# A change to a kernel

A Trainium2 kernel in Tile for eight cores. Each change is traced through the code before it is run; then its result is given, and at the end why.

## The inputs

From the reference program:

~~~python
kernel_name = 'mk_adaln_d1_jaxref_r4_c55e5d'
_drawn_inputs = setup_float32
def setup_float32(seed: int=0):
    np.random.seed(seed)
    _w = jnp.asarray
    def _L0_attn_setup():
        import jax, jax.numpy as jnp
        import numpy as np
        B, T = (4, 512)
        D_MODEL = 256
        N_HEADS = 8
        HEAD_DIM = 64
        KV_LRANK = 64
        def _orthogonalize_per_head(w):
            chunks = w.reshape(N_HEADS, HEAD_DIM, D_MODEL)
            def ns(m):
                A = m @ m.T
                Bm = 1.5 * jnp.eye(HEAD_DIM, dtype=m.dtype) - 0.5 * A
                return Bm @ m
            return jax.vmap(ns)(chunks).reshape(w.shape)
        key = jax.random.key(0)
        ks = jax.random.split(key, 6)
        def lin(k, out_dim, in_dim):
            bound = 1.0 / np.sqrt(in_dim)
            return jax.random.uniform(k, (out_dim, in_dim), jnp.float32, -bound, bound)
        Wq = _orthogonalize_per_head(lin(ks[0], N_HEADS * HEAD_DIM, D_MODEL))
        return {'x': jax.random.normal(ks[1], (B, T, D_MODEL), jnp.float32), 'Wq': Wq, 'Wkv_down': lin(ks[2], KV_LRANK, D_MODEL), 'Wk_up': lin(ks[3], N_HEADS * HEAD_DIM, KV_LRANK), 'Wv_up': lin(ks[4], N_HEADS * HEAD_DIM, KV_LRANK), 'Wo': lin(ks[5], D_MODEL, N_HEADS * HEAD_DIM)}
    _L0_attn_in = _L0_attn_setup()
    def _L0_ffn_setup():
        import jax, jax.numpy as jnp
        import numpy as np
        R = 64
        key = jax.random.key(0)
        k1, k2, k3 = jax.random.split(key, 3)
        B, S, D_IN, D_OUT = (8, 1024, 256, 256)
        x = jax.random.normal(k1, (B, S, D_IN), dtype=jnp.float32)
        weight = jax.random.normal(k2, (D_OUT, D_IN), dtype=jnp.float32) * (1.0 / np.sqrt(D_IN))
        disha = jax.random.normal(k3, (R, D_OUT), dtype=jnp.float32) * 0.01
        return {'x': x, 'weight': weight, 'disha': disha}
    _L0_ffn_in = _L0_ffn_setup()
    _L0_c = _w((lambda *s: np.random.randn(*s).astype(np.float32) * 0.05)(16, 256))
    _L0_wmod = _w((lambda *s: np.random.randn(*s).astype(np.float32) * 0.05)(256, 6 * 256) * 256 ** (-0.5))
    _d = {'L0_attn_x': _L0_attn_in['x'], 'L0_attn_Wq': _L0_attn_in['Wq'], 'L0_attn_Wkv_down': _L0_attn_in['Wkv_down'], 'L0_attn_Wk_up': _L0_attn_in['Wk_up'], 'L0_attn_Wv_up': _L0_attn_in['Wv_up'], 'L0_attn_Wo': _L0_attn_in['Wo'], 'L0_ffn_weight': _L0_ffn_in['weight'], 'L0_ffn_disha': _L0_ffn_in['disha'], 'L0_c': _L0_c, 'L0_wmod': _L0_wmod}
    _x0 = _d['L0_attn_x']
    _d['L0_attn_x'] = jax.random.normal(jax.random.fold_in(jax.random.key(0), 1), (16, 1024, 256), dtype=_x0.dtype)
    del _x0
    return _d
def setup_float32(seed=0):
    import zlib
    import numpy as np
    out = dict(_drawn_inputs(seed))
    spreads = {}
    factors = {'L0_attn_Wq': 8.0,
     'L0_attn_Wkv_down': 8.0,
     'L0_attn_Wk_up': 8.0,
     'L0_attn_Wv_up': 8.0,
     'L0_attn_Wo': 8.0,
     'L0_ffn_weight': 5.997,
     'L0_ffn_disha': 37.496}
    for name, (base, spread) in spreads.items():
        noise = np.random.default_rng([zlib.crc32(name.encode()), seed]).standard_normal(out[name].shape)
        drawn = base * np.exp(spread * noise) if base else spread * noise
        out[name] = jnp.asarray(drawn.astype(out[name].dtype))
    for name, factor in factors.items():
        out[name] = (out[name] * factor).astype(out[name].dtype)
    return out
def setup_inputs():
    return {k: jnp.asarray(v).astype(jnp.bfloat16) for k, v in setup_float32(0).items()}
~~~

## The kernel

This version passes the check below.

~~~python
import concourse.tile as tile
from concourse import bass, mybir
from concourse.libnrt import (
    PhysicalAddress,
    get_dma_mask_from_physical,
    logical_to_physical_core_id,
)
from concourse.masks import make_identity
F32 = mybir.dt.float32
F16 = mybir.dt.float16
BF = mybir.dt.bfloat16
ACT = mybir.ActivationFunctionType
ALU = mybir.AluOpType
AX = mybir.AxisListType
ENG = mybir.EngineType
N_B = 2
EPS = 1e-5
def input_shard_spec():
    eight = ("core_a", "core_b", "hbm")
    return {
        "L0_attn_x": (eight, None, None),
        "L0_c": (eight, None),
    }
def kernel(tc, ins, outs):
    nc = tc.nc
    x = ins["L0_attn_x"]
    out = outs[0]
    with (
        tc.sbuf_pool(name="const", bufs=1) as const,
        tc.sbuf_pool(name="work", bufs=2) as work,
        tc.psum_pool(name="mx", bufs=2) as mxp,
        tc.psum_pool(name="sp", bufs=1) as sp,
        tc.psum_pool(name="acc", bufs=2) as accp,
    ):
        _body(tc, nc, ins, x, out, const, work, mxp, sp, accp)
def _body(tc, nc, ins, x, out, const, work, mxp, sp, accp):
    V, S, G, T = nc.vector, nc.scalar, nc.gpsimd, nc.tensor
    def ring():
        return mxp.tile([128, 2, 512], F32, tag="mx", name="mx")
    def acc(shape, dt=F32):
        return accp.tile(shape, dt, tag="acc", name="acc")
    xs = [const.tile([128, 4, 256], BF, name=f"x_{f}") for f in range(4)]
    def load_x(f):
        b, qh = divmod(f, 2)
        nc.sync.dma_start(
            xs[f][:],
            x[b, qh * 512 : (qh + 1) * 512, :].rearrange("(p t) d -> p t d", t=4),
        )
    cT = const.tile([128, 2, N_B], BF, name="cT")
    with nc.allow_non_contiguous_dma(reason="512 values of c, transposed"):
        for b in range(N_B):
            nc.scalar.dma_start(
                cT[:, :, b], ins["L0_c"][b, :].rearrange("(k p) -> p k", p=128)
            )
    S.preload_act_table_set("natural_log_exp_and_others")
    load_x(0)
    load_x(1)
    wd = const.tile([64, 256], BF, name="wd")
    nc.sync.dma_start(wd[:], ins["L0_attn_Wkv_down"][:, :])
    wmod = const.tile([128, 2, 1536], BF, name="wmod")
    wmod_v = ins["L0_wmod"].rearrange("(k p) n -> p k n", p=128)
    nc.sync.dma_start(wmod[:, :, 0:512], wmod_v[:, :, 0:512])
    wq = const.tile([128, 4, 256], BF, name="wq")
    nc.sync.dma_start(wq[:], ins["L0_attn_Wq"].rearrange("(k p) n -> p k n", p=128))
    wk = const.tile([128, 4, 64], BF, name="wk")
    nc.sync.dma_start(wk[:], ins["L0_attn_Wk_up"].rearrange("(k p) n -> p k n", p=128))
    load_x(2)
    load_x(3)
    nc.sync.dma_start(wmod[:, :, 512:1536], wmod_v[:, :, 512:1536])
    wo = const.tile([128, 2, 512], BF, name="wo")
    nc.sync.dma_start(wo[:], ins["L0_attn_Wo"].rearrange("(k p) n -> p k n", p=128))
    wv = const.tile([128, 4, 64], BF, name="wv")
    nc.sync.dma_start(wv[:], ins["L0_attn_Wv_up"].rearrange("(k p) n -> p k n", p=128))
    wf = const.tile([128, 2, 256], BF, name="wf")
    nc.sync.dma_start(wf[:], ins["L0_ffn_weight"].rearrange("(k p) n -> p k n", p=128))
    dish = const.tile([128, 256], BF, name="dish")
    for i in range(2):
        nc.sync.dma_start(dish[i * 64 : (i + 1) * 64, :], ins["L0_ffn_disha"][:, :])
    idf = const.tile([128, 128], F32, name="idf")
    make_identity(nc, idf[:])
    id16 = const.tile([128, 128], F16, name="id16")
    G.tensor_copy(id16[:], idf[:])
    idb = const.tile([128, 128], BF, name="idb")
    G.tensor_copy(idb[:], idf[:])
    ones = const.tile([128, 128], F16, name="ones")
    G.memset(ones[:], 0.0)
    G.memset(ones[0:1, :], 16.0)
    G.memset(ones[64:65, :], 16.0)
    N_M = 3
    mrow = []
    m16 = []
    for i in range(N_M):
        t = const.tile([128, 512], F16, name=f"mrow{i}")
        G.memset(t[:], 0.0)
        mrow.append(t)
        t = const.tile([128, 32], F16, name=f"m16_{i}")
        G.memset(t[:], 0.0)
        m16.append(t)
    def stats(src, mv, k):
        st = work.tile([128, 6], F32, tag="bnst", name="bnst", bufs=4)
        V.bn_stats(st[:], src)
        V.bn_aggr(mv[:, k, :], st[:])
    def rstd_of(mv, rs, ks):
        ln = work.tile([128, 8], F32, tag="lnv", name="lnv")
        S.activation(ln[:, ks], mv[:, ks, 1], ACT.Ln, bias=eps_t[:, 0:1])
        S.activation(rs[:, ks], ln[:, ks], ACT.Exp, scale=-0.5)
    eps_t = const.tile([128, 1], F32, name="eps_t")
    V.memset(eps_t[:], EPS)
    xn = [None, None]
    lnst = {}
    def ln1_stats(b, half):
        if half == 0:
            mv = work.tile([128, 8, 2], F32, tag="mv1", name="mv1")
            rs = work.tile([128, 8], F32, tag="rs1", name="rs1")
            nb = work.tile([128, 8], F32, tag="nb1", name="nb1")
            lnst[b] = mv, rs, nb
            xn[b] = work.tile([128, 8, 256], F16, tag="xn", name="xn", bufs=1)
        mv, rs, nb = lnst[b]
        for k in range(half * 4, half * 4 + 4):
            stats(xs[b * 2 + half][:, k % 4, :], mv, k)
        ks = slice(half * 4, half * 4 + 4)
        rstd_of(mv, rs, ks)
        V.scalar_tensor_tensor(
            nb[:, ks], mv[:, ks, 0], -1.0, rs[:, ks], ALU.mult, ALU.mult
        )
    def ln1_norm(b, half, on_act):
        mv, rs, nb = lnst[b]
        for i in range(4):
            k = half * 4 + i
            src = xs[b * 2 + half][:, i, :]
            if i in on_act:
                S.activation(
                    xn[b][:, k, :], src, ACT.Identity,
                    scale=rs[:, k : k + 1], bias=nb[:, k : k + 1],
                )
            else:
                V.tensor_scalar(
                    xn[b][:, k, :], src, mv[:, k, 0:1], rs[:, k : k + 1],
                    ALU.subtract, ALU.mult,
                )
    sil = const.tile([128, 2, N_B], F32, name="sil")
    sil_b = const.tile([128, 3, 2, N_B], BF, name="sil_b")
    modT = const.tile([128, 4, 2, N_B], F32, name="modT")
    gate = const.tile([128, 2, N_B, 256], F32, name="gate")
    def silu_c():
        cf = work.tile([128, 2, N_B], F32, tag="cf", name="cf", bufs=1)
        V.tensor_copy(cf[:], cT[:])
        e = work.tile([128, 2, N_B], F32, tag="ce", name="ce", bufs=1)
        V.tensor_scalar_max(e[:], cf[:], -80.0)
        S.activation(e[:], e[:], ACT.Exp, scale=-1.0)
        V.tensor_scalar_add(e[:], e[:], 1.0)
        V.reciprocal(e[:], e[:])
        V.tensor_mul(sil[:], cf[:], e[:])
        rem = work.tile([128, 2, N_B], F32, tag="crem", name="crem", bufs=1)
        V.tensor_copy(sil_b[:, 0], sil[:])
        V.tensor_sub(rem[:], sil[:], sil_b[:, 0])
        V.tensor_copy(sil_b[:, 1], rem[:])
        V.tensor_sub(rem[:], rem[:], sil_b[:, 1])
        V.tensor_copy(sil_b[:, 2], rem[:])
        G.tensor_copy(rep[:], sil_b[:].unsqueeze(4).to_broadcast([128, 3, 2, N_B, 128]))
    rep = work.tile([128, 3, 2, N_B, 128], BF, tag="x1b", name="silrep", bufs=1)
    def modulation_T(js):
        ps = acc([128, 2, 2, N_B])
        for i, j in enumerate(js):
            blk = (0, 1, 3, 4)[j]
            for c in range(2):
                n = 0
                for k in range(2):
                    for s in range(2):
                        T.matmul(
                            ps[:, i, c, :],
                            lhsT=wmod[:, k, blk * 256 + c * 128 : blk * 256 + (c + 1) * 128],
                            rhs=sil_b[:, s, k, :],
                            start=n == 0, stop=n == 3,
                        )
                        n += 1
        for i, j in enumerate(js):
            V.tensor_scalar_add(modT[:, j], ps[:, i], float(j % 2))
    def gates(b):
        ps = acc([128, 2, 256])
        for j, blk in enumerate((2, 5)):
            n = 0
            for k in range(2):
                for s in range(3):
                    T.matmul(
                        ps[:, j, :], lhsT=rep[:, s, k, b, :],
                        rhs=wmod[:, k, blk * 256 : (blk + 1) * 256],
                        start=n == 0, stop=n == 5,
                    )
                    n += 1
        g = work.tile([128, 2, 256], F32, tag="x1T", name="graw", bufs=1)
        S.copy(g[:], ps[:])
        pos = work.tile([128, 2, 256], F32, tag="oT", name="gpos")
        neg = work.tile([128, 2, 256], F32, tag="oT", name="gneg")
        G.tensor_scalar_max(pos[:], g[:], 0.25)
        G.tensor_scalar_min(neg[:], g[:], -0.25)
        G.tensor_scalar(g[:], g[:], 0.0, None, ALU.is_ge)
        G.tensor_sub(pos[:], pos[:], neg[:])
        G.tensor_mul(pos[:], pos[:], g[:])
        G.tensor_add(gate[:, :, b, :], pos[:], neg[:])
    wdT = const.tile([128, 2, 128], F16, name="wdT")
    A = const.tile([128, 2, 4, 2, 64], F16, name="A")
    Bg = [const.tile([128, 4, 256], F16, name=f"Bg{b}") for b in range(N_B)]
    sbrow = [const.tile([128, 256], F32, name=f"sbrow{b}") for b in range(N_B)]
    avg = const.tile([128, 128], F32, name="avg")
    G.memset(avg[:], 1.0 / 256.0)
    W2g = [const.tile([128, 2, 256], F16, name=f"W2g{b}") for b in range(N_B)]
    def weights_q():
        ps = acc([128, 2, 64], BF)
        for k in range(2):
            T.transpose(ps[:, k, :], wd[:, k * 128 : (k + 1) * 128], idb[0:64, 0:64])
        for i in range(2):
            S.copy(wdT[:, :, i * 64 : (i + 1) * 64], ps[:])
        pa = ring()
        for h in range(2):
            for c in range(2):
                for p in range(4):
                    T.matmul(
                        pa[:, h, c * 256 + p * 64 : c * 256 + (p + 1) * 64],
                        lhsT=wq[h * 64 : (h + 1) * 64, p, c * 128 : (c + 1) * 128],
                        rhs=wk[h * 64 : (h + 1) * 64, p, :],
                        start=True, stop=True,
                    )
        for h in range(2):
            S.mul(
                A[:, :, :, h, :],
                pa[:, h, :].rearrange("d (c p r) -> d c p r", c=2, p=4),
                0.125,
            )
    woT = const.tile([128, 4, 256], BF, name="woT")
    W2 = const.tile([128, 2, 256], F32, name="W2")
    Bw = {}
    def w_oT(half):
        ps = acc([128, 2, 256], BF)
        for j in range(2):
            for o in range(2):
                T.transpose(
                    ps[:, j, o * 128 : (o + 1) * 128],
                    wo[:, o, (half * 2 + j) * 128 : (half * 2 + j + 1) * 128],
                    idb[:],
                )
        S.copy(woT[:, half * 2 : half * 2 + 2, :], ps[:])
    def w_2():
        ps = acc([128, 2, 256], BF)
        for c in range(2):
            for o in range(2):
                T.transpose(
                    ps[:, c, o * 128 : (o + 1) * 128],
                    wf[:, o, c * 128 : (c + 1) * 128], idb[:],
                )
        S.copy(W2[:], ps[:])
        G.tensor_tensor(
            W2[:], W2[:], dish[:].unsqueeze(1).to_broadcast([128, 2, 256]), ALU.add
        )
    def w_B(half):
        if half == 0:
            Bw[0] = const.tile([128, 4, 256], F16, name="Bw")
        pb = acc([128, 2, 256])
        for j in range(2):
            p = half * 2 + j
            for h in range(2):
                hs = slice(h * 64, (h + 1) * 64)
                T.matmul(
                    pb[hs, j, :],
                    lhsT=wv[hs, p, :], rhs=woT[hs, p, :], start=True, stop=True,
                )
        S.copy(Bw[0][:, half * 2 : half * 2 + 2, :], pb[:])
    def w_Bg(b):
        for half in range(2):
            hs = slice(half * 2, half * 2 + 2)
            G.tensor_tensor(
                Bg[b][:, hs], Bw[0][:, hs],
                gate[:, 0, b, :].unsqueeze(1).to_broadcast([128, 2, 256]), ALU.mult,
            )
    wg_ = {}
    def w_f0(b):
        wg = work.tile([128, 2, 256], F32, tag="x1h", name="wg", bufs=1)
        wg_[b] = wg
        G.tensor_tensor(
            wg[:], W2[:],
            gate[:, 1, b, :].unsqueeze(1).to_broadcast([128, 2, 256]), ALU.mult,
        )
        w16 = work.tile([128, 2, 256], F16, tag="w16", name="w16", bufs=1)
        G.tensor_copy(w16[:], wg[:])
        rep2 = work.tile([128, 2, 128], F16, tag="sbrep", name="sbrep", bufs=1)
        G.tensor_copy(rep2[:], modT[:, 2, :, b].unsqueeze(2).to_broadcast([128, 2, 128]))
        for c in range(2):
            G.tensor_scalar(
                wg[:, c, :], wg[:, c, :], modT[:, 3, c, b : b + 1], None, ALU.mult
            )
        wg_[b] = wg, w16, rep2
    def w_f1(b):
        wg, w16, rep2 = wg_[b]
        ps = acc([128, 2, 256])
        for c in range(2):
            T.matmul(
                ps[:, 0, :], lhsT=rep2[:, c, :], rhs=w16[:, c, :],
                start=c == 0, stop=c == 1,
            )
        for c in range(2):
            T.matmul(
                ps[:, 1, :], lhsT=avg[:], rhs=wg[:, c, :], start=c == 0, stop=c == 1
            )
        S.copy(sbrow[b][:], ps[:, 0, :])
        cm = work.tile([128, 256], F32, tag="cm", name="cm", bufs=1)
        S.copy(cm[:], ps[:, 1, :])
        G.tensor_tensor(
            W2g[b][:], wg[:], cm[:].unsqueeze(1).to_broadcast([128, 2, 256]), ALU.subtract
        )
    hT, latd, lat16, latn = {}, {}, {}, {}
    def prep_hT(b, half):
        if half == 0:
            hT[b] = work.tile([128, 2, 1024], F16, tag="hT", name="hT")
        ps = acc([128, 2, 512], F16)
        for c in range(2):
            for k in range(4):
                T.transpose(
                    ps[:, c, k * 128 : (k + 1) * 128],
                    xn[b][:, half * 4 + k, c * 128 : (c + 1) * 128], id16[:],
                )
        for c in range(2):
            o = hT[b][:, c, half * 512 : (half + 1) * 512]
            if c == 0:
                V.tensor_scalar(
                    o, ps[:, c], modT[:, 1, c, b : b + 1], modT[:, 0, c, b : b + 1],
                    ALU.mult, ALU.add,
                )
            else:
                S.activation(
                    o, ps[:, c], ACT.Identity,
                    scale=modT[:, 1, c, b : b + 1], bias=modT[:, 0, c, b : b + 1],
                )
    lf = {}
    def prep_lat(b, th):
        if th == 0:
            lat16[b] = work.tile([128, 1024], F16, tag="lat16", name="lat16")
            lf[b] = work.tile([128, 1024], F32, tag="x1", name="lf")
        sl = slice(th * 512, (th + 1) * 512)
        ps = acc([128, 512])
        for c in range(2):
            T.matmul(
                ps[:], lhsT=wdT[:, c, :], rhs=hT[b][:, c, sl], start=c == 0, stop=c == 1
            )
        if b == 0:
            V.tensor_scalar_mul(lat16[b][:, sl], ps[:], 1.0 / 16.0)
        else:
            S.mul(lat16[b][:, sl], ps[:], 1.0 / 16.0)
        S.copy(lf[b][:, sl], ps[:])
    def prep_diff(b):
        d = work.tile([128, 1024], F16, tag="latd", name="latd")
        latd[b] = d
        eff = work.tile([128, 128], F32, tag="eff", name="eff", bufs=1)
        for c in range(8):
            sl = slice(c * 128, (c + 1) * 128)
            if c == 0:
                G.tensor_copy(d[:, sl], lf[b][:, sl])
                G.tensor_copy(eff[:], d[:, sl])
                continue
            G.tensor_sub(d[:, sl], lf[b][:, sl], eff[:])
            if c < 7:
                G.tensor_add(eff[:], eff[:], d[:, sl])
    def prep_latn(b):
        ln = work.tile([128, 8, 65], F16, tag="latn", name="latn")
        latn[b] = ln
        ps = acc([128, 8, 64])
        for k in range(8):
            for c in range(2):
                T.matmul(
                    ps[:, k, :], lhsT=hT[b][:, c, k * 128 : (k + 1) * 128],
                    rhs=wdT[:, c, 0:64], start=c == 0, stop=c == 1,
                )
        G.memset(ln[:, :, 64:65], 1.0)
        S.copy(ln[:, :, 0:64], ps[:])
    units = [(b, qh, p) for b in range(N_B) for qh in range(2) for p in range(4)]
    NU = len(units)
    qT, mp, P, O = {}, {}, {}, {}
    On = {}
    mt = {}
    HS = (slice(0, 64), slice(64, 128))
    def q_proj(u):
        b, qh, p = units[u]
        ps = acc([128, 512])
        for c in range(2):
            T.matmul(
                ps[:], lhsT=A[:, c, p, :, :].rearrange("d h r -> d (h r)"),
                rhs=hT[b][:, c, qh * 512 : (qh + 1) * 512],
                start=c == 0, stop=c == 1,
            )
        q = work.tile([128, 512], F16, tag="qT", name="qT", bufs=8)
        S.copy(q[:], ps[:])
        qT[u] = q
    def max_mm(u, i, h):
        b, qh, p = units[u]
        t, kh = i // 2, i % 2
        if (u, i) not in mt:
            mt[(u, i)] = mxp.tile([128, 2, 512], F32, tag="mx", name="mx")
        T.matmul(
            mt[(u, i)][:, h, :], lhsT=qT[u][HS[h], t * 128 : (t + 1) * 128],
            rhs=lat16[b][HS[h], kh * 512 : (kh + 1) * 512], start=True, stop=True,
        )
    def max_red(u, i):
        t, kh = i // 2, i % 2
        if i == 0:
            mp[u] = work.tile([128, 2, 2, 4], F32, tag="mp", name="mp", bufs=3)
        V.tensor_reduce(mp[u][:, kh, :, t], mt.pop((u, i))[:], AX.X, ALU.max, negate=True)
    def max_out(u):
        m = m16[u % N_M]
        V.tensor_tensor(
            m[:].rearrange("p (t e) -> p e t", e=8)[:, 0:2],
            mp[u][:, 0], mp[u][:, 1], ALU.min,
        )
        mT = work.tile([128, 32], F16, tag="mT", name="mT", bufs=3)
        V.transpose(mT[:], m[:])
        for h in range(2):
            nc.sync.dma_start(
                mrow[u % N_M][h * 64 : h * 64 + 1, :].rearrange(
                    "o (n i) -> o n i", n=16
                ),
                mT[:].rearrange("(n e) i -> e n i", e=8)[h],
            )
    def m_add(u, h):
        T.matmul(
            sbank[h][:], lhsT=ones[HS[h], :], rhs=mrow[u % N_M][HS[h], :],
            start=True, stop=False, skip_group_check=True,
        )
    sbank = [sp.tile([128, 512], F32, name=f"sbank{h}") for h in range(2)]
    def st_mm(u, c, h):
        b, qh, p = units[u]
        hs = HS[h]
        if c == 0:
            if h == 0:
                P[u] = work.tile([128, 8, 2, 512], F16, tag="P", name="P", bufs=2)
        T.matmul(
            sbank[h][:].rearrange("k (b t i) -> k b t i", b=4, t=4),
            lhsT=latd[b][hs, c * 128 : (c + 1) * 128],
            rhs=qT[u][hs, :].rearrange("r (t b i) -> r b t i", t=4, b=4),
            start=False, stop=True, skip_group_check=True,
        )
    def st_exp(u, c, h):
        S.activation(
            P[u][:, c, h, :].rearrange("k (t b i) -> k b t i", t=4, b=4),
            sbank[h][:].rearrange("k (b t i) -> k b t i", b=4, t=4), ACT.Exp,
        )
    def p_tile(u, ks, c, h, t):
        return P[u][ks, c, h, t * 128 : (t + 1) * 128]
    def av_mm(u, half, ts):
        b, qh, p = units[u]
        if half == 0 and 0 in ts:
            O[u] = [acc([128, 4, 65]) for h in range(2)]
        for t in ts:
            for c in range(8):
                for h in (half, 1 - half):
                    ks = HS[h ^ half]
                    T.matmul(
                        O[u][h][:, t, :], lhsT=p_tile(u, ks, c, h, t),
                        rhs=latn[b][ks, c, :],
                        start=half == 0 and c == 0 and t == 0,
                        stop=half == 1 and c == 7, skip_group_check=True,
                    )
    def av_stream(u, cs):
        b, qh, p = units[u]
        if 0 in cs:
            O[u] = [acc([128, 4, 65]) for h in range(2)]
        for c in cs:
            for h in range(2):
                for t in range(4):
                    T.matmul(
                        O[u][h][:, t, :], lhsT=p_tile(u, slice(0, 128), c, h, t),
                        rhs=latn[b][:, c, :],
                        start=c == 0 and t == 0, stop=c == 7, skip_group_check=True,
                    )
    of_ = {}
    def o_copy(u, h):
        if h == 0:
            of_[u] = work.tile([128, 2, 4, 65], F32, tag="of", name="of")
        S.copy(of_[u][:, h], O[u][h][:])
    def o_norm(u):
        b, qh, p = units[u]
        if p == 0:
            On[(b, qh)] = work.tile([128, 4, 8, 64], F16, tag="On", name="On")
        rc = work.tile([128, 2, 4], F32, tag="rc", name="rc")
        V.reciprocal(rc[:], of_[u][:, :, :, 64])
        for h in range(2):
            G.tensor_tensor(
                On[(b, qh)][:, :, p * 2 + h, :], of_[u][:, h, :, 0:64],
                rc[:, h].unsqueeze(2).to_broadcast([128, 4, 64]), ALU.mult,
            )
    def o_last(u):
        b, qh, p = units[u]
        rc = work.tile([128, 2, 4], F32, tag="rc", name="rc")
        for h in range(2):
            V.reciprocal(rc[:, h], O[u][h][:, :, 64])
            V.tensor_tensor(
                On[(b, qh)][:, :, p * 2 + h, :], O[u][h][:, :, 0:64],
                rc[:, h].unsqueeze(2).to_broadcast([128, 4, 64]), ALU.mult,
            )
    outsb = {}
    gbuf = [const.tile([128, 7, 4, 256], BF, name=f"gbuf{f}") for f in range(4)]
    oT, x1, x1h, x1b, x1T, mv2, rs2 = {}, {}, {}, {}, {}, {}, {}
    def ph_tr(f, tt, on_dve=False):
        b, qh = divmod(f, 2)
        ps = acc([128, 2, 4, 128], F16)
        for j in range(2):
            for p in range(4):
                T.transpose(
                    ps[:, j, p, :],
                    On[(b, qh)][:, tt * 2 + j, p * 2 : p * 2 + 2, :].rearrange(
                        "q h r -> q (h r)"
                    ),
                    id16[:],
                )
        oT[(f, tt)] = work.tile([128, 2, 4, 128], F16, tag="oT", name="oT")
        if on_dve:
            V.tensor_copy(oT[(f, tt)][:], ps[:])
        else:
            S.copy(oT[(f, tt)][:], ps[:])
    def ph_op(f, tt):
        b, qh = divmod(f, 2)
        if tt == 0:
            x1h[f] = work.tile([128, 4, 256], F16, tag="x1h", name="x1h", bufs=1)
            x1b[f] = work.tile([128, 4, 256], F32, tag="x1b", name="x1b", bufs=1)
            mv2[f] = work.tile([128, 8, 2], F32, tag="mv2", name="mv2")
            rs2[f] = work.tile([128, 8], F32, tag="rs2", name="rs2")
        po = acc([128, 2, 256])
        for j in range(2):
            for p in range(4):
                T.matmul(
                    po[:, j, :], lhsT=oT[(f, tt)][:, j, p, :], rhs=Bg[b][:, p, :],
                    start=p == 0, stop=p == 3,
                )
        ts = slice(tt * 2, tt * 2 + 2)
        V.tensor_tensor(x1h[f][:, ts, :], po[:], xs[f][:, ts, :], ALU.add)
        for t in (tt * 2, tt * 2 + 1):
            stats(x1h[f][:, t, :], mv2[f], t)
        G.tensor_tensor(
            x1b[f][:, ts, :], x1h[f][:, ts, :],
            sbrow[b][:].unsqueeze(1).to_broadcast([128, 2, 256]), ALU.add,
        )
    def ph_rs(f, tts):
        for tt in tts:
            rstd_of(mv2[f], rs2[f], slice(tt * 2, tt * 2 + 2))
    def ph_xt(f, tts=(0, 1)):
        n = len(tts)
        ps = acc([128, 2, n * 256], F16)
        for c in range(2):
            for i in range(2 * n):
                T.transpose(
                    ps[:, c, i * 128 : (i + 1) * 128],
                    x1h[f][:, tts[0] * 2 + i, c * 128 : (c + 1) * 128], id16[:],
                )
        if f not in x1T:
            x1T[f] = work.tile([128, 2, 512], F16, tag="x1T", name="x1T", bufs=1)
        S.copy(x1T[f][:, :, tts[0] * 256 : tts[0] * 256 + n * 256], ps[:])
    def ph_ff(f, tt):
        b, qh = divmod(f, 2)
        if tt == 0:
            outsb[f] = work.tile([128, 4, 256], BF, tag="ob", name="ob", bufs=3)
        pf = acc([128, 2, 256])
        for j in range(2):
            t = tt * 2 + j
            for c in range(2):
                T.matmul(
                    pf[:, j, :], lhsT=x1T[f][:, c, t * 128 : (t + 1) * 128],
                    rhs=W2g[b][:, c, :], start=c == 0, stop=c == 1,
                )
        for j in range(2):
            t = tt * 2 + j
            V.scalar_tensor_tensor(
                outsb[f][:, t, :], pf[:, j, :], rs2[f][:, t : t + 1], x1b[f][:, t, :],
                ALU.mult, ALU.add,
            )
    pieces = [(0, 0, 4), (1, 0, 4), (2, 0, 4), (3, 0, 2), (3, 2, 2)]
    def exchange(cc, send_i, store_is):
        def logical(arm, r):
            return logical_to_physical_core_id(
                arm.logical - arm.logical % 8 + r,
                arm.node_id_4 if hasattr(arm, "node_id_4") else 0,
                trn_type="TRN2",
            )
        for arm in tc.SwitchCoreId([ENG.Pool, ENG.SP], n=128):
            me = arm.logical % 8
            if me and send_i is not None:
                f, t0, nt = pieces[send_i]
                dst = logical(arm, 0)
                pa = PhysicalAddress.from_phys(dst, node_id=arm.pa.node_id)
                cc.remote_dma(
                    gbuf[f][:, me - 1, t0 : t0 + nt], outsb[f][:, t0 : t0 + nt],
                    remote_sem=cc.sems[send_i], pid=pa.pnc, routing_id=pa.rid,
                    dma_engine_mask=get_dma_mask_from_physical(arm.pa.phys, dst),
                )
            if not me:
                if send_i == 0:
                    cc.wait_entry_barrier(synchronizes=[gbuf[0][:]])
                for i in store_is:
                    f, t0, nt = pieces[i]
                    ts = slice(t0, t0 + nt)
                    view = out.rearrange("(r b) (q p t) d -> b q p r t d", b=N_B, q=2, t=4)[
                        f // 2, f % 2
                    ]
                    total = 0
                    for k in range(1, 8):
                        mask = get_dma_mask_from_physical(logical(arm, k), arm.pa.phys)
                        total += bin(mask).count("1")
                    nc.sync.dma_start(view[:, 0, ts], outsb[f][:, ts])
                    cc.wait_inc(cc.sems[i], total, acquire=[gbuf[f][:, :, ts]])
                    if nt == 4:
                        nc.sync.dma_start(
                            view[:, 1:8].rearrange("p r t d -> p r (t d)"),
                            gbuf[f][:].rearrange("p r t d -> p r (t d)"),
                        )
                    else:
                        nc.sync.dma_start(
                            view[:, 1:8, ts].rearrange("p r t d -> p r (t d)"),
                            gbuf[f][:, :, ts].rearrange("p r t d -> p r (t d)"),
                        )
    LAG = 12
    misc = {}
    def at(g, f, *args):
        misc.setdefault(g, []).append((f, args))
    def slot(u, c):
        return LAG + 8 * u + c
    with tc.collective(
        replica_groups=[list(range(8))], shared_outs=[g[:] for g in gbuf],
        sems=len(pieces),
    ) as cc:
        silu_c()
        ln1_stats(0, 0)
        ln1_norm(0, 0, (0, 1, 2, 3))
        ln1_stats(0, 1)
        modulation_T((0, 1))
        prep_hT(0, 0)
        ln1_norm(0, 1, (3,))
        weights_q()
        prep_hT(0, 1)
        for th in range(2):
            prep_lat(0, th)
        q_proj(0)
        prep_diff(0)
        ln1_stats(1, 0)
        ln1_stats(1, 1)
        at(0, q_proj, 1)
        at(1, ln1_norm, 1, 0, (0, 1, 2, 3))
        at(1, prep_latn, 0)
        at(2, ln1_norm, 1, 1, (0, 1, 2, 3))
        at(2, q_proj, 2)
        at(3, prep_hT, 1, 0)
        at(4, prep_hT, 1, 1)
        at(5, prep_lat, 1, 0)
        at(6, prep_lat, 1, 1)
        at(6, prep_diff, 1)
        at(7, prep_latn, 1)
        for u in range(3, 8):
            at(5 + u, q_proj, u)
        at(slot(0, 3), gates, 0)
        at(slot(0, 4), w_oT, 0)
        at(slot(0, 5), w_oT, 1)
        at(slot(0, 6), w_2)
        at(slot(0, 7), gates, 1)
        at(slot(1, 4), modulation_T, (2, 3))
        at(slot(1, 5), w_B, 0)
        at(slot(1, 6), w_B, 1)
        at(slot(1, 6), w_Bg, 0)
        at(slot(1, 7), w_f0, 0)
        at(slot(2, 6), w_f1, 0)
        at(slot(2, 7), w_Bg, 1)
        at(slot(3, 2), w_f0, 1)
        at(slot(3, 6), w_f1, 1)
        for u in range(8, NU):
            at(slot(u - 4, 5), q_proj, u)
        for f in range(3):
            v = 4 * f + 4
            at(slot(v, 7), ph_tr, f, 0)
            at(slot(v + 1, 5), ph_tr, f, 1)
            at(slot(v + 1, 6), ph_op, f, 0)
            at(slot(v + 1, 7), ph_op, f, 1)
            at(slot(v + 2, 2), ph_rs, f, (0, 1))
            at(slot(v + 2, 5), ph_xt, f)
            at(slot(v + 2, 6), ph_ff, f, 0)
            at(slot(v + 2, 7), ph_ff, f, 1)
            at(slot(v + 2, 7), exchange, cc, f, ())
            at(slot(v + 3, 7), exchange, cc, None, (f,))
        with tc.manual_schedule(engines={ENG.PE, ENG.Activation}):
            for g in range(LAG + NU * 8):
                m = divmod(g, 8) if g < NU * 8 else None
                st = divmod(g - LAG, 8) if g >= LAG else None
                u, c = st or (0, 0)
                if u and c in (1, 2):
                    av_mm(u - 1, 0, (c * 2 - 2, c * 2 - 1))
                if st and c == 0:
                    m_add(u, 0)
                    if m:
                        max_mm(*m, 1)
                    st_mm(u, c, 0)
                    m_add(u, 1)
                    st_exp(u, c, 0)
                    if m:
                        max_mm(*m, 0)
                    st_mm(u, c, 1)
                else:
                    if st:
                        st_mm(u, c, 0)
                    if m:
                        max_mm(*m, 1)
                    if st:
                        st_exp(u, c, 0)
                        st_mm(u, c, 1)
                    if m:
                        max_mm(*m, 0)
                if m:
                    max_red(*m)
                    if m[1] == 0 and m[0]:
                        max_out(m[0] - 1)
                    if g == NU * 8 - 1:
                        max_out(NU - 1)
                if st:
                    st_exp(u, c, 1)
                if u and c in (3, 4):
                    av_mm(u - 1, 1, (c * 2 - 6, c * 2 - 5))
                    if c == 4:
                        o_copy(u - 1, 0)
                if u and c == 5:
                    o_copy(u - 1, 1)
                    o_norm(u - 1)
                if u == NU - 1 and c >= 5:
                    av_stream(u, ((0, 1, 2), (3, 4, 5), (6,))[c - 5])
                for f, args in misc.get(g, ()):
                    f(*args)
            av_stream(NU - 1, (7,))
            o_last(NU - 1)
            ph_tr(3, 0)
            ph_tr(3, 1, True)
            ph_op(3, 0)
            ph_op(3, 1)
            ph_xt(3, (0,))
            ph_rs(3, (0,))
            ph_ff(3, 0)
            exchange(cc, 3, ())
            ph_xt(3, (1,))
            ph_rs(3, (1,))
            ph_ff(3, 1)
        exchange(cc, 4, (3, 4))
~~~

## The check

Each version is built for the chip and then run in the instruction-level simulator with its race detector on. The run must end, and the outputs must be finite and agree with the reference within bounds. A version can fail by a data race, a semaphore race, a deadlock, NaN or inf, wrong values, a read of memory that it has not written, or a refusal by the build. The simulator fills memory that was never written with NaN and refuses most reads of bytes that still belong to an earlier tile. Tile gives a tile its slot at its first write; tiles of one tag take their slots in the order in which the code first writes them, while other ready work may be reordered; a deadlock over slots is found when the kernel is built.

## Change 1, to the kernel above

~~~diff
--- before.py
+++ after.py
@@ -512,30 +512,33 @@
         oT[(f, tt)] = work.tile([128, 2, 4, 128], F16, tag="oT", name="oT")
         if on_dve:
             V.tensor_copy(oT[(f, tt)][:], ps[:])
-        else:
-            S.copy(oT[(f, tt)][:], ps[:])
-    def ph_op(f, tt):
+            return
+        S.copy(oT[(f, tt)][:, 0], ps[:, 0])
+        after.append(lambda: S.copy(oT[(f, tt)][:, 1], ps[:, 1]))
+    after = []
+    def ph_op(f, t):
         b, qh = divmod(f, 2)
-        if tt == 0:
+        if t == 0:
             x1h[f] = work.tile([128, 4, 256], F16, tag="x1h", name="x1h", bufs=1)
             x1b[f] = work.tile([128, 4, 256], F32, tag="x1b", name="x1b", bufs=1)
             mv2[f] = work.tile([128, 8, 2], F32, tag="mv2", name="mv2")
             rs2[f] = work.tile([128, 8], F32, tag="rs2", name="rs2")
-        po = acc([128, 2, 256])
-        for j in range(2):
-            for p in range(4):
-                T.matmul(
-                    po[:, j, :], lhsT=oT[(f, tt)][:, j, p, :], rhs=Bg[b][:, p, :],
-                    start=p == 0, stop=p == 3,
-                )
-        ts = slice(tt * 2, tt * 2 + 2)
-        V.tensor_tensor(x1h[f][:, ts, :], po[:], xs[f][:, ts, :], ALU.add)
-        for t in (tt * 2, tt * 2 + 1):
-            stats(x1h[f][:, t, :], mv2[f], t)
-        G.tensor_tensor(
-            x1b[f][:, ts, :], x1h[f][:, ts, :],
-            sbrow[b][:].unsqueeze(1).to_broadcast([128, 2, 256]), ALU.add,
-        )
+        po = acc([128, 256])
+        for p in range(4):
+            T.matmul(
+                po[:], lhsT=oT[(f, t // 2)][:, t % 2, p, :], rhs=Bg[b][:, p, :],
+                start=p == 0, stop=p == 3,
+            )
+        V.tensor_tensor(x1h[f][:, t, :], po[:], xs[f][:, t, :], ALU.add)
+        G.tensor_tensor(x1b[f][:, t, :], x1h[f][:, t, :], sbrow[b][:], ALU.add)
+    def ph_st(f, ts):
+        for t in ts:
+            st = work.tile([128, 6], F32, tag="bnst", name="bnst", bufs=4)
+            V.bn_stats(st[:], x1h[f][:, t, :])
+            st_[(f, t)] = st
+        for t in ts:
+            V.bn_aggr(mv2[f][:, t, :], st_[(f, t)][:])
+    st_ = {}
     def ph_rs(f, tts):
         for tt in tts:
             rstd_of(mv2[f], rs2[f], slice(tt * 2, tt * 2 + 2))
@@ -550,7 +553,12 @@
                 )
         if f not in x1T:
             x1T[f] = work.tile([128, 2, 512], F16, tag="x1T", name="x1T", bufs=1)
-        S.copy(x1T[f][:, :, tts[0] * 256 : tts[0] * 256 + n * 256], ps[:])
+        cs = slice(tts[0] * 256, tts[0] * 256 + n * 256)
+        if n == 1:
+            S.copy(x1T[f][:, :, cs], ps[:])
+            return
+        S.copy(x1T[f][:, 0, cs], ps[:, 0])
+        after.append(lambda: S.copy(x1T[f][:, 1, cs], ps[:, 1]))
     def ph_ff(f, tt):
         b, qh = divmod(f, 2)
         if tt == 0:
@@ -570,7 +578,7 @@
                 ALU.mult, ALU.add,
             )
     pieces = [(0, 0, 4), (1, 0, 4), (2, 0, 4), (3, 0, 2), (3, 2, 2)]
-    def exchange(cc, send_i, store_is):
+    def exchange(cc, send_i, store_is, part=None):
         def logical(arm, r):
             return logical_to_physical_core_id(
                 arm.logical - arm.logical % 8 + r,
@@ -601,18 +609,17 @@
                     for k in range(1, 8):
                         mask = get_dma_mask_from_physical(logical(arm, k), arm.pa.phys)
                         total += bin(mask).count("1")
-                    nc.sync.dma_start(view[:, 0, ts], outsb[f][:, ts])
-                    cc.wait_inc(cc.sems[i], total, acquire=[gbuf[f][:, :, ts]])
-                    if nt == 4:
-                        nc.sync.dma_start(
-                            view[:, 1:8].rearrange("p r t d -> p r (t d)"),
-                            gbuf[f][:].rearrange("p r t d -> p r (t d)"),
-                        )
-                    else:
-                        nc.sync.dma_start(
-                            view[:, 1:8, ts].rearrange("p r t d -> p r (t d)"),
-                            gbuf[f][:, :, ts].rearrange("p r t d -> p r (t d)"),
-                        )
+                    if part == 0:
+                        nc.sync.dma_start(view[:, 0, ts], outsb[f][:, ts])
+                    if part != 1:
+                        cc.wait_inc(cc.sems[i], total, acquire=[gbuf[f][:, :, ts]])
+                    lo, hi = (0, 7) if part is None else ((0, 3), (3, 7))[part]
+                    if part is None:
+                        nc.sync.dma_start(view[:, 0, ts], outsb[f][:, ts])
+                    nc.sync.dma_start(
+                        view[:, 1 + lo : 1 + hi, ts].rearrange("p r t d -> p r (t d)"),
+                        gbuf[f][:, lo:hi, ts].rearrange("p r t d -> p r (t d)"),
+                    )
     LAG = 12
     misc = {}
     def at(g, f, *args):
@@ -666,20 +673,25 @@
         at(slot(3, 2), w_f0, 1)
         at(slot(3, 6), w_f1, 1)
         for u in range(8, NU):
-            at(slot(u - 4, 5), q_proj, u)
+            at(slot(u - 4, 0 if u < 9 else 7 if u % 4 == 1 else 0), q_proj, u)
         for f in range(3):
             v = 4 * f + 4
             at(slot(v, 7), ph_tr, f, 0)
             at(slot(v + 1, 5), ph_tr, f, 1)
             at(slot(v + 1, 6), ph_op, f, 0)
             at(slot(v + 1, 7), ph_op, f, 1)
-            at(slot(v + 2, 2), ph_rs, f, (0, 1))
-            at(slot(v + 2, 5), ph_xt, f)
-            at(slot(v + 2, 6), ph_ff, f, 0)
-            at(slot(v + 2, 7), ph_ff, f, 1)
-            at(slot(v + 2, 7), exchange, cc, f, ())
-            at(slot(v + 3, 7), exchange, cc, None, (f,))
-        with tc.manual_schedule(engines={ENG.PE, ENG.Activation}):
+            at(slot(v + 2, 0), ph_st, f, (0, 1))
+            at(slot(v + 2, 5), ph_op, f, 2)
+            at(slot(v + 2, 6), ph_op, f, 3)
+            at(slot(v + 2, 7), ph_xt, f)
+            at(slot(v + 3, 0), ph_st, f, (2, 3))
+            at(slot(v + 3, 2), ph_rs, f, (0, 1))
+            at(slot(v + 3, 5), ph_ff, f, 0)
+            at(slot(v + 3, 6), ph_ff, f, 1)
+            at(slot(v + 3, 6), exchange, cc, f, ())
+            at(slot(v + 4 + (f < 2), 0), exchange, cc, None, (f,), 0)
+            at(slot(v + 5 + (f < 2), 0) if f < 2 else slot(v + 4, 1), exchange, cc, None, (f,), 1)
+        with tc.manual_schedule(engines={ENG.PE, ENG.Activation, ENG.DVE}):
             for g in range(LAG + NU * 8):
                 m = divmod(g, 8) if g < NU * 8 else None
                 st = divmod(g - LAG, 8) if g >= LAG else None
@@ -720,17 +732,28 @@
                         o_copy(u - 1, 0)
                 if u and c == 5:
                     o_copy(u - 1, 1)
+                if u and c == 6:
                     o_norm(u - 1)
-                if u == NU - 1 and c >= 5:
-                    av_stream(u, ((0, 1, 2), (3, 4, 5), (6,))[c - 5])
+                if u == NU - 1 and c == 7:
+                    av_stream(u, range(6))
+                todo = after[:]
+                del after[:]
                 for f, args in misc.get(g, ()):
                     f(*args)
-            av_stream(NU - 1, (7,))
+                for f in todo:
+                    f()
+            av_stream(NU - 1, (6, 7))
             o_last(NU - 1)
             ph_tr(3, 0)
             ph_tr(3, 1, True)
+            for f in after:
+                f()
             ph_op(3, 0)
             ph_op(3, 1)
+            ph_st(3, (0, 1))
+            ph_op(3, 2)
+            ph_op(3, 3)
+            ph_st(3, (2, 3))
             ph_xt(3, (0,))
             ph_rs(3, (0,))
             ph_ff(3, 0)
~~~

### Trace

1. The hunks, in order.
 - `ph_tr`: the `oT` copy is split. Half 0 is copied at once; half 1 goes into the list `after`.
 - `ph_op`: one token tile `t` per call, with `po = acc([128, 256])`. Statistics move to the new `ph_st`, using tag `bnst` and dict `st_`.
 - `ph_xt`: the same split for `n == 2`, touching tag `x1T`.
 - `exchange`: new argument `part`. It splits the gather store into `gbuf[f][:, 0:3]` and `[:, 3:7]`, and reorders the local store and `wait_inc` on `cc.sems[i]`.
 - Schedule: `q_proj` slots, `ph_*` slots and exchange slots move, and `ENG.DVE` joins the manual schedule.
 - Loop: `o_norm` moves to c == 6, `av_stream` to c == 7, and `after` is drained after `misc`.
 - Tail: drains `after`, calls four `ph_op` and two `ph_st`.

2. Do the deferred copies run, and with the right tiles? `ps`, `f`, `tt` and `cs` in each lambda are locals of the enclosing call, so the loop's own `f` does not disturb them. `todo = after[:]; del after[:]` is taken before `misc`, so a copy appended at trip g runs at the end of trip g+1. `ph_tr(0, 0)` at slot(4,7) has its second copy at slot(5,0), and `ph_op(0, 0)` reads `oT[(0,0)][:, 0]` at slot(5,6). `ph_tr(0, 1)` at slot(5,5) finishes at slot(5,6), and its first reader is `ph_op(0, 2)` at slot(6,5). `ph_xt(0)` at slot(6,7) finishes at slot(7,0), and `ph_ff` reads at slot(7,5). In the tail, `for f in after: f()` runs before `ph_op(3, 0)`. Every reader follows its writer.

3. Can `acc`, with two slots, deadlock now that a tile outlives its trip and DVE is also in written order?
 - slot(5,5): `ph_tr(0,1)` takes X. slot(5,6): `ph_op(0,0)` takes Y, released by its own `V.tensor_tensor`; the drain then releases X.
 - slot(5,7): `q_proj(9)` and `ph_op(0,1)` take one each.
 - slot(6,7): `ph_xt(0)` takes X. slot(7,0): `q_proj(11)` takes Y, released by `S.copy(q[:], ps[:])`; the drain releases X. slot(7,1): `av_mm(6, 0, ...)` needs both, and both are released by earlier ACT instructions.
 - `O[u-1]` is held from c = 1 to the copies at c = 4 and 5, which precede `misc` at c = 5.
 - Last: `ph_ff(2,0)` at slot(15,5) and `ph_ff(2,1)` at slot(15,6) are released by DVE before later work; `av_stream(15, range(6))` at c = 7 takes two. In the tail `o_last` frees them before `ph_tr(3, 0)` and `ph_tr(3, 1, True)`.
 Each first write has a free slot in written order, so the order of PE, ACT and DVE holds no cycle here.

4. Other tags. `x1h[f]` (one slot) is written from slot(v+1,6) and last read at slot(v+3,0); the next tile begins at slot(v+5,6). `x1b[f]` is last read at slot(v+3,6), again before slot(v+5,6). `x1T` is last read at slot(v+3,6), with the next write at slot(v+6,7) or in the tail. `bnst` has four slots and two live tiles. `oT` has two slots, and both tiles of one f end by slot(v+2,6).

5. Is each `q_proj` early enough? For u = 8 the slot is slot(4,0), g = 44, before `max_mm(8, 0)` at g = 64. For u = 9 it is slot(5,7), g = 59, before 72. For u = 13 it is slot(9,7), g = 91, before 104. For u = 15 it is slot(11,0), g = 100, before 120. `qT` has eight slots, and `qT[0]` had its last read at slot(0,7), g = 19. This closes.

6. `ph_st` writes `mv2[f][:, t, :]` for t = 0, 1 at slot(v+2,0) and for t = 2, 3 at slot(v+3,0). `ph_rs(f, (0, 1))` reads all four at slot(v+3,2). The rows `x1h[f][:, 2]` and `[:, 3]` come from `ph_op` at slot(v+2,5) and (v+2,6). In the tail both `ph_st` calls precede `ph_rs`. `rs2` is read by `ph_ff` at slot(v+3,5). The order is right.

7. `o_norm(u - 1)` at c == 6 still precedes `ph_tr(f, 0)` at slot(v,7), which reads `On` of units 4f to 4f+3 (`o_norm(v - 1)` runs at u = v). `av_stream(15, range(6))` at c = 7 reads `P[15]` chunks 0 to 5, whose `st_exp` calls are earlier; chunks 6 and 7 follow after the loop. This closes.

8. `exchange` with `part`. Part 0 does the local store, `cc.wait_inc`, then rows 0 to 2 of `gbuf`; part 1 does only rows 3 to 6, without a wait. Is part 1 ordered after the wait? Both are issued on SP, and the wait of part 0 sits earlier on that same sequencer, so the data have landed. With `part is None` the wait now precedes the local store, which costs time only. `view[:, 1 + lo : 1 + hi, ts]` covers ranks 1 to 3 and 4 to 7, all seven together.

9. Do all part calls execute? The lines are `at(slot(v + 4 + (f < 2), 0), exchange, cc, None, (f,), 0)` and `at(slot(v + 5 + (f < 2), 0) if f < 2 else slot(v + 4, 1), exchange, cc, None, (f,), 1)`, with `slot(u, c)` = 12 + 8u + c.
 - f = 0, v = 4: slot(9,0) = 84 and slot(10,0) = 92.
 - f = 1, v = 8: slot(13,0) = 116 and slot(14,0) = 124.
 - f = 2, v = 12: slot(16,0) = 12 + 128 = 140 and slot(16,1) = 141.
 The loop is `for g in range(LAG + NU * 8)`, that is range(12 + 128), with last g = 139. `misc` is read only by `misc.get(g, ())` inside that loop, so entries 140 and 141 are never called. The old place was `slot(v + 3, 7)` = slot(15,7) = 139, the last trip.

10. Does anything else store piece 2? The send `exchange(cc, 2, ())` at slot(15,6) = 138 runs, so cores 1 to 7 write `gbuf[2]` and raise `cc.sems[2]`. The tail calls `exchange(cc, 3, ())` and `exchange(cc, 4, (3, 4))`; pieces 3 and 4 both belong to f = 3. No call has 2 in `store_is`. Core 0 therefore never writes `out` for b = 1, q = 0 of any of the eight ranks: 8 × 512 rows of 256. The same omission drops the only `cc.wait_inc(cc.sems[2], ...)`. Whether the builder or race detector objects to increments never awaited is not shown by the printed lines.

11. Weighing. Steps 2 to 8 give no deadlock, race or illegal operand. Step 9 is certain on every schedule: a quarter of the output is never written. Memory never written holds NaN in the simulator, so the output should come back non-finite in those rows. A complaint about the unconsumed `sems[2]` is possible but rests on unseen behaviour. The forecast is NaN in the output.

Verdict before the run: it produces NaN or inf (chance of passing: 3 in 100).

### Result

The version failed with a semaphore race.

~~~text
concourse.bass_interp.WorkerRaceCondition: Worker process crashed during simulation: 1 (exit code 1)
Worker 1 raised bass_rust.SemaphoreRace: Pool (I-13053) clears semaphore 103:collective_2_88 from 80 to 0 but is not ordered after these increments of it, which may then land after it:
core 1 (I-4604) (incremented it to 16)
core 5 (I-4603) (incremented it to 24)
core 7 (I-4601) (incremented it to 32)
core 3 (I-4606) (incremented it to 48)
core 2 (I-4605) (incremented it to 64)
core 4 (I-4602) (incremented it to 72)
core 6 (I-4600) (incremented it to 80)
~~~

## Trying a fix

Steps 9 and 10 found it: piece 2's storing calls at trips 140 and 141 never run. Semaphore 103, collective_2_88, is likely `cc.sems[2]`; cores 1 to 7 raise it to 80 with no announced wait before Pool clears it. Both calls need a trip inside the loop.

~~~diff
--- before.py
+++ after.py
@@ -690,6 +690,6 @@
             at(slot(v + 3, 6), ph_ff, f, 1)
             at(slot(v + 3, 6), exchange, cc, f, ())
-            at(slot(v + 4 + (f < 2), 0), exchange, cc, None, (f,), 0)
-            at(slot(v + 5 + (f < 2), 0) if f < 2 else slot(v + 4, 1), exchange, cc, None, (f,), 1)
+            at(slot(v + 5, 0) if f < 2 else slot(v + 3, 7), exchange, cc, None, (f,), 0)
+            at(slot(v + 6, 0) if f < 2 else slot(v + 3, 7), exchange, cc, None, (f,), 1)
         with tc.manual_schedule(engines={ENG.PE, ENG.Activation, ENG.DVE}):
             for g in range(LAG + NU * 8):
~~~

Both calls for f = 2 now run at trip 139, part 0 before part 1, so the count of `cc.sems[2]` is announced and all seven rows of `gbuf[2]` are stored. Pieces 0 and 1 keep trips 84, 92, 116 and 124. The remaining risk is the split across two switches, where part 1 relies on the wait declared in the earlier one, and a fault in the new DVE order that the race hid. Neither shows in the code. Chance of passing: 85 in 100.

The patched version passed the check.

The run confirms that with both calls at trip 139 the check passes; no chip run was made. The patch cures the fault. It gives up the two separate trips meant for piece 2. "Both calls need a trip inside the loop" is too narrow: direct calls after the loop, next to `exchange(cc, 3, ())`, would also announce the count and store the rows.

## Why change 1 failed

The rule that decides is a settled tool fact: at kernel end every announced count is waited for, and a count that no executed call announces is not. Before the change the call for piece 2 ran at slot(15,7), the last trip, and announced it. A chip would be harmed too: the version before the patch never writes piece 2 into `out`, a quarter of it. Whether an increment would also land after the clear there was not run.

The trace in hindsight. Steps 9 and 10 reached the cause, but step 11 ranked it wrongly. Step 10 left open whether anything objects to increments never awaited, and step 11 chose NaN from the unwritten rows. A send that still ran beside a lost announcement was visible in the code, and the check lists semaphore races. The unwritten rows are real, but the run stopped at the race, so NaN from them was never shown.

Step 8 reaches a true answer by a false reason: "the wait of part 0 sits earlier on that same sequencer". `cc.wait_inc` as called here executes nothing and holds no engine. Part 1 is safe because `acquire=[gbuf[f][:, :, ts]]` covers all seven rows, including its rows 3 to 6, and its later read waits for the count. Likewise, the call placed before the local store does not make that store wait for the count, since that store does not touch `gbuf`, so "which costs time only" in step 8 rests on a wait that is not there. The slot numbers in steps 5 and 9 recount correctly.

To carry over. When scheduled collective work is moved to later slots, check each computed slot against the loop's last trip; if a receive is lost while its send remains, look first at the semaphore left without an announced count, then at the missing output.
